# Pacing of the GpSimd indirect row scatters to x_buf and y_buf by their completion semaphores

A Trainium2 kernel in raw Bass, reviewed for correctness before it was run.

## The reference

~~~python
import numpy as np
import jax
import jax.numpy as jnp
def _softmax(x, axis=-1):
    return jax.nn.softmax(x, axis=axis)
def _gelu(x):
    return jax.nn.gelu(x, approximate=True)
def _silu(x):
    return jax.nn.silu(x)
def _sigmoid(x):
    return jax.nn.sigmoid(x)
def _layernorm(x, axis=-1, eps=1e-05):
    m = jnp.mean(x, axis=axis, keepdims=True)
    v = jnp.var(x, axis=axis, keepdims=True)
    return (x - m) / jnp.sqrt(v + eps)
def _scatter_add(tgt, idx, src, axis=0):
    return tgt.at[idx].add(src)
def _segment_sum(src, seg, n):
    return jax.ops.segment_sum(src, seg, n)
kernel_name = 'mk_seq_postln_d1_jaxref_r4_9dc92a'
def setup_inputs(seed: int=0):
    np.random.seed(seed)
    _w = jnp.asarray
    def _L0_attn_setup():
        import jax, jax.numpy as jnp
        import numpy as np
        D_MODEL = 256
        D_STATE = 64
        EXPAND = 2
        D_INNER = D_MODEL * EXPAND
        DT_RANK = 32
        B, L = (4, 1024)
        key = jax.random.key(seed)
        ks = jax.random.split(key, 8)
        s = lambda fan_in: 1.0 / np.sqrt(fan_in)
        return {'x': jax.random.normal(ks[0], (B, L, D_MODEL), dtype=jnp.float32), 'W_in': jax.random.uniform(ks[1], (2 * D_INNER, D_MODEL), minval=-s(D_MODEL), maxval=s(D_MODEL)), 'conv_w': jax.random.uniform(ks[2], (D_INNER, 1, 4), minval=-s(4), maxval=s(4)), 'conv_b': jax.random.uniform(ks[3], (D_INNER,), minval=-s(4), maxval=s(4)), 'W_x': jax.random.uniform(ks[4], (DT_RANK + 2 * D_STATE, D_INNER), minval=-s(D_INNER), maxval=s(D_INNER)), 'W_dt': jax.random.uniform(ks[5], (D_INNER, DT_RANK), minval=-s(DT_RANK), maxval=s(DT_RANK)), 'b_dt': jax.random.uniform(ks[6], (D_INNER,), minval=-s(DT_RANK), maxval=s(DT_RANK)), 'W_out': jax.random.uniform(ks[7], (D_MODEL, D_INNER), minval=-s(D_INNER), maxval=s(D_INNER))}
    _L0_attn_in = _L0_attn_setup()
    def _L0_ffn_setup():
        import jax, jax.numpy as jnp
        import numpy as np
        E = 16
        K = 4
        NG = 4
        TG = 2
        SCALE = 2.5
        NORM_TOPK = True
        H = 256
        I = 128
        SH_I = I * 2
        B, S = (2, 512)
        key = jax.random.key(seed)
        ks = jax.random.split(key, 9)
        def w(k, shape, fan_in):
            return jax.random.normal(k, shape, jnp.float32) * (1.0 / np.sqrt(fan_in))
        return {'hidden_states': jax.random.normal(ks[0], (B, S, H), jnp.float32), 'gate_w': w(ks[1], (E, H), H), 'gate_bias': jnp.zeros((E,), jnp.float32), 'Wg': w(ks[2], (E, I, H), H), 'Wu': w(ks[3], (E, I, H), H), 'Wd': w(ks[4], (E, H, I), I), 'Ws_g': w(ks[5], (SH_I, H), H), 'Ws_u': w(ks[6], (SH_I, H), H), 'Ws_d': w(ks[7], (H, SH_I), SH_I)}
    _L0_ffn_in = _L0_ffn_setup()
    _d = {'L0_attn_x': _L0_attn_in['x'], 'L0_attn_W_in': _L0_attn_in['W_in'], 'L0_attn_conv_w': _L0_attn_in['conv_w'], 'L0_attn_conv_b': _L0_attn_in['conv_b'], 'L0_attn_W_x': _L0_attn_in['W_x'], 'L0_attn_W_dt': _L0_attn_in['W_dt'], 'L0_attn_b_dt': _L0_attn_in['b_dt'], 'L0_attn_W_out': _L0_attn_in['W_out'], 'L0_ffn_gate_w': _L0_ffn_in['gate_w'], 'L0_ffn_gate_bias': _L0_ffn_in['gate_bias'], 'L0_ffn_Wg': _L0_ffn_in['Wg'], 'L0_ffn_Wu': _L0_ffn_in['Wu'], 'L0_ffn_Wd': _L0_ffn_in['Wd'], 'L0_ffn_Ws_g': _L0_ffn_in['Ws_g'], 'L0_ffn_Ws_u': _L0_ffn_in['Ws_u'], 'L0_ffn_Ws_d': _L0_ffn_in['Ws_d']}
    _x0 = _d['L0_attn_x']
    _d['L0_attn_x'] = jax.random.normal(jax.random.fold_in(jax.random.key(seed), 1), (2, 2048, 256), dtype=_x0.dtype)
    del _x0
    return _d
def reference(L0_attn_x, L0_attn_W_in, L0_attn_conv_w, L0_attn_conv_b, L0_attn_W_x, L0_attn_W_dt, L0_attn_b_dt, L0_attn_W_out, L0_ffn_gate_w, L0_ffn_gate_bias, L0_ffn_Wg, L0_ffn_Wu, L0_ffn_Wd, L0_ffn_Ws_g, L0_ffn_Ws_u, L0_ffn_Ws_d):
    def _L0_attn_ref(x, W_in, conv_w, conv_b, W_x, W_dt, b_dt, W_out):
        import jax, jax.numpy as jnp
        import numpy as np
        D_MODEL = 256
        D_STATE = 64
        EXPAND = 2
        D_INNER = D_MODEL * EXPAND
        DT_RANK = 32
        B, L = (4, 1024)
        Bsz, Lseq, _ = x.shape
        d_inner = W_in.shape[0] // 2
        shortcut = x
        xz = jnp.einsum('bld,ed->ble', x, W_in)
        xs, z = (xz[..., :d_inner], xz[..., d_inner:])
        xc = jax.lax.conv_general_dilated(xs.transpose(0, 2, 1), conv_w, (1,), [(3, 0)], dimension_numbers=('NCH', 'OIH', 'NCH'), feature_group_count=d_inner)
        xc = jax.nn.silu(xc + conv_b[None, :, None]).transpose(0, 2, 1)
        xp = jnp.einsum('ble,fe->blf', xc, W_x)
        dt = xp[..., :DT_RANK]
        a = jax.nn.softplus(jnp.einsum('blr,er->ble', dt, W_dt) + b_dt)
        y = xc * a
        out = jnp.einsum('ble,de->bld', y * jax.nn.silu(z), W_out)
        return out + shortcut
    def _L0_ffn_ref(hidden_states, gate_w, gate_bias, Wg, Wu, Wd, Ws_g, Ws_u, Ws_d):
        import jax, jax.numpy as jnp
        import numpy as np
        E = 16
        K = 4
        NG = 4
        TG = 2
        SCALE = 2.5
        NORM_TOPK = True
        H = 256
        I = 128
        SH_I = I * 2
        B, S = (2, 512)
        x = hidden_states
        b, s, h = x.shape
        n = b * s
        xf = x.reshape(n, h)
        logits = xf @ gate_w.T
        scores = jax.nn.sigmoid(logits)
        sfc = scores + gate_bias
        epg = E // NG
        grp = sfc.reshape(n, NG, epg)
        g_scores = jax.lax.top_k(grp, 2)[0].sum(-1)
        _, gidx = jax.lax.top_k(g_scores, TG)
        gmask = jax.nn.one_hot(gidx, NG, dtype=sfc.dtype).sum(1)
        emask = jnp.repeat(gmask, epg, axis=1)
        masked = jnp.where(emask > 0, sfc, -jnp.inf)
        _, topk_idx = jax.lax.top_k(masked, K)
        topk_w = jnp.take_along_axis(scores, topk_idx, axis=1)
        if K > 1 and NORM_TOPK:
            topk_w = topk_w / (topk_w.sum(-1, keepdims=True) + 1e-20)
        topk_w = topk_w * SCALE
        cw = (jax.nn.one_hot(topk_idx, E, dtype=topk_w.dtype) * topk_w[..., None]).sum(1)
        hg = jnp.einsum('nh,eih->nei', xf, Wg)
        hu = jnp.einsum('nh,eih->nei', xf, Wu)
        act = jax.nn.silu(hg) * hu
        y = jnp.einsum('nei,ne,ehi->nh', act, cw, Wd)
        shared = jax.nn.silu(xf @ Ws_g.T) * (xf @ Ws_u.T) @ Ws_d.T
        y = y + shared
        return (x + y.reshape(b, s, h)).astype(hidden_states.dtype)
    x = L0_attn_x
    x = _layernorm(x + _L0_attn_ref(x, L0_attn_W_in, L0_attn_conv_w, L0_attn_conv_b, L0_attn_W_x, L0_attn_W_dt, L0_attn_b_dt, L0_attn_W_out), axis=-1)
    x = _layernorm(x + _L0_ffn_ref(x, L0_ffn_gate_w, L0_ffn_gate_bias, L0_ffn_Wg, L0_ffn_Wu, L0_ffn_Wd, L0_ffn_Ws_g, L0_ffn_Ws_u, L0_ffn_Ws_d), axis=-1)
    return x
_drawn_inputs = setup_inputs
def setup_inputs(seed=0):
    import zlib
    import numpy as np
    out = dict(_drawn_inputs(seed))
    spreads = {'L0_ffn_gate_bias': (0.0, 0.1)}
    factors = {'L0_attn_W_x': 6.592, 'L0_attn_W_dt': 6.322, 'L0_attn_b_dt': 5.03}
    for name, (base, spread) in spreads.items():
        noise = np.random.default_rng([zlib.crc32(name.encode()), seed]).standard_normal(out[name].shape)
        drawn = base * np.exp(spread * noise) if base else spread * noise
        out[name] = jnp.asarray(drawn.astype(out[name].dtype))
    for name, factor in factors.items():
        out[name] = (out[name] * factor).astype(out[name].dtype)
    return out
~~~

## The kernel before

This version passed the check below.

Parts that the change does not touch are left out, as marked.

~~~python
import concourse.bass as bass
from concourse import mybir
from contextlib import ExitStack
P = 128
F32 = mybir.dt.float32
F32R = mybir.dt.float32r
BF16 = mybir.dt.bfloat16
I32 = mybir.dt.int32
ALU = mybir.AluOpType
ACT = mybir.ActivationFunctionType
AX_X = mybir.AxisListType.X
EPS = 1e-5
SCALE = 2.5
TOP = 4
GROUPS_KEPT = 2
CAP_STEP = 2e38
RSQRT_MAGIC = float(0x5F3759DF)
EXP_MAX = 2.0 ** 60
def mamba_moe(nc, x_tok, x_T, w_in_T, conv_w, conv_b, w_x_T, w_dt_T, b_dt, w_out_T,
              gate_w_T, gate_bias, wg_T, wu_T, wd_T, ws_g_T, ws_u_T, ws_d_T, out, seq_len):
    N, D = x_tok.shape
    DI = w_in_T.shape[1] // 2
    R = w_dt_T.shape[0]
    TAPS = conv_w.shape[2]
    E, _, I = wg_T.shape
    SH = ws_d_T.shape[0]
    T = 512
    NT = N // T
    SUB = T // P
    KD, KI, KS = D // P, DI // P, SH // P
    NG = 4
    EG = E // NG
    ROW = D + 2 * E
    HALVES = 2
    HT = NT // HALVES
    CAP = N + P
    IDLE = E * CAP
    RING = 4
    EARLY = (HT * T * TOP - E * (P - 1)) // P // (SUB * RING) * SUB * RING
    NTILES = -(-(N * TOP + E * (P - 1)) // P // (SUB * RING)) * SUB * RING
    LISTED = (EARLY, NTILES - EARLY)
    CUTS = (2, 3)
    WHOLE = NT - HT + 1
    CLASSES = WHOLE + len(CUTS) + 1
    HALO = TAPS - 1
    x_buf = nc.dram_tensor("x_buf", (IDLE + P, ROW), F32).ap()
    y_buf = nc.dram_tensor("y_buf", (TOP * N, D), F32).ap()
    gu_hi_buf = nc.dram_tensor("gu_hi_buf", (P, E * KD * 2 * I), F32).ap()
    d_hi_buf = nc.dram_tensor("d_hi_buf", (P, E * D), F32).ap()
    with ExitStack() as ctx:
        def sb(name, shape, dt=F32, scope=ctx):
            return scope.enter_context(nc.sbuf_tensor(name, shape, dt))
        def sem(name):
            return ctx.enter_context(nc.semaphore(name))
        psum = ctx.enter_context(nc.psum_tensor("psum", [P, 8, T], F32))
# ... lines 56 to 61 left out
        LEAD = 1
# ... lines 63 to 73 left out
        NSEG = CLASSES * E
# ... lines 75 to 81 left out
        NORMED = 20
# ... lines 83 to 94 left out
        KDT = 3 * R + 2
        WCOLS = 1024
# ... lines 97 to 152 left out
        ROWS = len(row)
# ... lines 154 to 161 left out
        IDS = 2 * RING
# ... lines 163 to 169 left out
        EARLY_OUT = [*y_out, *(y_pair[n][:, i, :, :] for n in range(2) for i in range(2))]
        LATE_OUT = [*(row_flat[n][:, 0:SUB * D].rearrange("p (b d) -> p b d", d=D) for n in range(2)), *y_out]
# ... lines 172 to 175 left out
        LATE_IN = SUB * HT // 2
# ... lines 177 to 211 left out
        TABLE_STEPS = (17, 29)
# ... lines 213 to 215 left out
        NQ = NTILES // SUB
        MOST_TILES = (N * TOP + E * (P - 1)) // P
# ... lines 218 to 230 left out
        EQS = EARLY // SUB
        HQ = quads_done((HT - 1) * T)
        NB = NTILES // SUB // RING
        HG = HT + 1
        assert EQS < HQ and NT - HG >= 2
        def half_of(j, u):
            return int((j if isinstance(j, int) else j.min_val) * RING + u >= HQ)
        def each_quad(iteration):
            for q in range(NQ):
                iteration(0, q)
        BESIDE = SUB * HG
        HALF_QUADS = (22, 23, 25, 26, 28, 29, 31, 32, 34, 35)
        SUM_QUADS = (22, 24, 25, 27, 28, 30, 31, 33, 34, 35)
        PAIRS_LOADED = (24, 25, 27, 28, 30, 31, 33, 34)
        BLOCK_PAIRS = BESIDE // 2
        LATE_BLOCKS = range(SUB * HG, SUB * NT)
        MOST_BLOCKS, LAST_BLOCKS = LATE_BLOCKS[:-SUB], LATE_BLOCKS[-SUB:]
        UNPAIRED = MOST_BLOCKS[7:8]
        PAIRED = [b for b in LATE_BLOCKS if b not in UNPAIRED]
        PICKED = {q: [b for b in reversed(LAST_BLOCKS) if quads_done((b + 1) * P) > q] for q in range(NQ - 2, NQ)}
        SENT = NQ - len(PICKED)
        assert [len(v) for v in PICKED.values()] == [2, 1]
        FIRST_NORM, EARLY_NORMED = 29, 8
        NORMS = ((0, EARLY_NORMED), (EARLY_NORMED, BESIDE), (BESIDE, SUB * (NT - 1)), (SUB * (NT - 1), SUB * NT))
        SLOTS = (0, EARLY_NORMED, 0, SUB * (NT - 1) - BESIDE)
        NORM_FIRST = {NQ - 2: (3, 4), NQ - 1: (4, 7)}
        NORM_BEHIND = {NQ - 5: (0, 1), NQ - 4: (1, 2), NQ - 3: (2, 3), NQ - 1: (7, 8)}
        assert all(a + n[1] - n[0] <= NORMED for a, n in zip(SLOTS, NORMS))
        assert 2 * sum(q < FIRST_NORM for q in SUM_QUADS[1:]) >= EARLY_NORMED
        ACT_NORMED = SUB * NT - 2
        STORED = ((0, 8), (8, 14), (14, 20), (20, 24), (24, 28))
        STORES = len(STORED) + 2
        RINGS = (len(EARLY_OUT), len(LATE_OUT))
        def out_slot(q):
            return q % RINGS[0] if q < HQ else (q - HQ) % RINGS[1]
        def out_buffer(q):
            return (EARLY_OUT if q < HQ else LATE_OUT)[out_slot(q)]
        def y_left(eng, q):
            if q < 0:
                return
            h = half_of(0, q)
            at_least(eng, f"y_sent{out_slot(q)}_{h}", 16 * SUB * ((q - HQ * h) // RINGS[h] + 1))
        def out_free(eng, q):
            if q < HQ:
                y_left(eng, q - RINGS[0])
            elif q < HQ + 2:
                at_least(eng, "table_done", 4)
                at_least(eng, f"sent{q - HQ}", 16 * SUB * TOP * len(range(q - HQ, NT, ROWS)))
            elif q < HQ + RINGS[1]:
                for early in range(HQ - RINGS[0], HQ):
                    if EARLY_OUT[out_slot(early)] is LATE_OUT[out_slot(q)]:
                        y_left(eng, early)
            else:
                y_left(eng, q - RINGS[1])
        def results_sent(eng, h, end):
            for b in range(RINGS[h]):
                at_least(eng, f"y_sent{b}_{h}", 16 * SUB * len(range(HQ * h + b, min(end, SENT), RINGS[h])))
        def pick_of(q, n):
            at = tiles_in[:, q - SENT, :, :].rearrange("p b r -> p (b r)")
# ... lines 290 to 294 left out
        GU_COLS, D_COLS = KD * 2 * I, D
        GU_PIECES, PIECES = E * GU_COLS // WCOLS, (E * GU_COLS + E * D_COLS) // WCOLS
# ... lines 297 to 302 left out
        RAW_FIRST = E // 2
        PIECES_OF = [(0, 1, 2, 3), (4, 5, 6, 7), (8,), (9,), (10,), (11,)] + [()] * (NT - 6)
        assert sum(map(len, PIECES_OF)) == PIECES
        UP = slice(0, 2)
        def x_turned(q, k):
            return psum[:, 2 if k == 0 else 1 if q == 0 else 5, :]
        TABLE_TILE = HT + 2
        GU_FREE, D_FREE = (5, 13), 8
        LATE_RANKS, LATE_SIZES, LATE_TABLE = 0, 3, 5
        SETTLED = 5
        PADS_AT = (7, 8, 9, 10)
        HALO_STEPS = 5
        PAIRS = KI // 2
        def x_bank(c):
            return c % 2
        DT_BANK = 2
        SPARE_BANK = 6
        SUM_BANK = 3
        SUM_BANKS = ((2, 5), (0, 1), (SUM_BANK, 4))
        assert all(a < b for a, b in zip(SUM_QUADS[:-1], HALF_QUADS[1:])) and LATE_TABLE + 1 < HALF_QUADS[0]
        def dt_bank(t, c):
            if c < 2:
                return 4 + c
            return c - 2 if t == NT - 1 else 4 + c if t == 0 else 2 + c
        def z_bank(c):
            return 2 + c % 2
# ... lines 329 to 333 left out
        def _(sp_):
# ... lines 335 to 364 left out
            for e in range(E):
                for i, w in enumerate((wg_T, wu_T)):
                    sp_.dma_start(raw_gu[:, e, :, i * I:(i + 1) * I],
                                  w[e, :, :].rearrange("(k p) i -> p k i", p=P)) \
                       .then_inc(s["raw_in0" if e < RAW_FIRST else "raw_in1"], 16)
            for e in range(0, E, SUB):
                sp_.dma_start(raw_d[:, e:e + SUB, :], wd_T[e:e + SUB, :, :].rearrange("e p d -> p e d")) \
                   .then_inc(s["raw_in1"], 16)
            def keep_high(i):
                at_least(sp_, "w_high", i + 1)
                if i < GU_PIECES:
                    to = gu_hi_buf[:, i * WCOLS:(i + 1) * WCOLS]
                else:
                    to = d_hi_buf[:, (i - GU_PIECES) * WCOLS:(i - GU_PIECES + 1) * WCOLS]
                sp_.dma_start(to, w_hi_now[:, :].bitcast(F32)).then_inc(s["w_stored"], 16)
# ... lines 380 to 382 left out
            EQ = E // SUB
            def rows_sent(tiles):
                for i in range(ROWS):
                    at_least(sp_, f"sent{i}", 16 * SUB * TOP * len(range(i, tiles, ROWS)))
            load_x(2)
            for t in range(NT - 1):
# ... lines 389 to 404 left out
            def load_gu(first, end):
                sp_.dma_start(ew_gu_hi[:, first:end, :, :].rearrange("p e k i -> p (e k i)").bitcast(F32),
                              gu_hi_buf[:, first * GU_COLS:end * GU_COLS]).then_inc(s["gu_hi_in"], 16)
            def load_d(first, end):
                sp_.dma_start(ew_d_hi[:, first:end, :].rearrange("p e d -> p (e d)").bitcast(F32),
                              d_hi_buf[:, first * D_COLS:end * D_COLS]).then_inc(s["d_hi_in"], 16)
            def load_weights_up():
                at_least(sp_, "w_stored", 16 * PIECES)
                load_gu(0, GU_FREE[0])
                at_least(sp_, "m_done", KI * NT)
                at_least(sp_, "wx_mm", NT)
                load_gu(GU_FREE[0], GU_FREE[1])
                at_least(sp_, "wdt_mm", KI * NT)
                at_least(sp_, "w_low", PIECES)
                load_gu(GU_FREE[1], E)
            def load_weights_down():
                at_least(sp_, "wout_mm", 2 * NT)
                at_least(sp_, "sent2", 16 * SUB * TOP * len(range(2, NT, ROWS)))
                load_d(D_FREE, E)
                at_least(sp_, "sgu_mm", KS * NT)
                load_d(0, D_FREE)
            def load_pair(i):
                if i == 0:
                    results_sent(sp_, 0, HQ)
                results_sent(sp_, 1, quads_done((2 * i // SUB + 1) * T))
                at_least(sp_, f"pair_used{i % 2}", i // 2)
                for b in range(2):
                    sp_.dma_start(y_pair[i % 2][:, b, :, :], y_buf.rearrange("(n p k) d -> p n k d", k=TOP, p=P)
                                  [:, 2 * i + b, :, :]).then_inc(s[f"pair_in{i % 2}"], 16)
            def load_tiles(j, u):
                q, slot, turn, _ = quad(j, u)
                if isinstance(q, int) and q == EQS:
                    at_least(sp_, "pads_out", 16 * (1 + E))
                    rows_sent(NT)
                    at_least(sp_, "table_done", 4)
                if is_first(j, u - 2):
                    load_weights_up()
                at_least(sp_, "y_id_done", 2 * SUB * (q - RING + 1))
                at_least(sp_, "t_mm", KD * (q - RING + 1))
                for i, first in enumerate(table_values(sp_, tile_at, q, IDLE)[:tiles_of(q)]):
                    sp_.dma_start(tiles_in[:, slot, i, :], x_buf[bass.ds(first, P), :]) \
                       .then_inc(s[f"tile_in{slot}"], 16)
                if q in PAIRS_LOADED:
                    load_pair(PAIRS_LOADED.index(q))
                if q == RING - 1:
                    load_weights_down()
                for g in range(EQ):
                    if PADS_AT[g] == q:
                        at_least(sp_, "pad_at_done", 1)
                        pads(g)
            each_quad(load_tiles)
            def load_late(blocks):
                for b in blocks:
                    u = late_slot(b)
                    sp_.dma_start(y_in[u][:, :, :], y_buf.rearrange("(n p k) d -> p n k d", k=TOP, p=P)
                                  [:, b, :, :]).then_inc(s[f"y_in{u}"], 16)
            for i in range(len(PAIRS_LOADED), BLOCK_PAIRS):
                load_pair(i)
            def store(first, end):
                at_least(sp_, "o_done", end)
                sp_.dma_start(out.rearrange("(n p) d -> p n d", p=P)[:, first:end, :],
                              res[:, first:end, :]).then_inc(s["stored"], 16)
            at_least(sp_, "gu_mm", NQ)
            for g in range(HG, NT - 1):
                results_sent(sp_, 1, quads_done((g + 1) * T))
                load_late(range(SUB * g, SUB * (g + 1)))
            for first, end in zip((0, *CUTS), (*CUTS, SUB)):
                results_sent(sp_, 1, quads_done((NT - 1) * T + end * P))
                load_late(LAST_BLOCKS[first:end])
            for b in LAST_BLOCKS[0:2]:
                at_least(sp_, f"y_in{late_slot(b)}", 16)
            for first, end in STORED:
                store(first, end)
            at_least(sp_, "o_done_dve", SUB * NT - ACT_NORMED)
            sp_.dma_start(out.rearrange("(n p) d -> p n d", p=P)[:, ACT_NORMED:, :],
                          res[:, ACT_NORMED:, :]).then_inc(s["stored"], 16)
            at_least(sp_, "stored", 16 * STORES)
        @block.gpsimd
        def _(pool):
            nc.gpsimd.memset(ident[:, :], 0.0).then_inc(s["pool_set"], 1)
            pool.wait_ge(s["pool_set"], 1)
            nc.gpsimd.affine_select(out=ident[:, :], in_=ident[:, :], compare_op=ALU.not_equal, fill=1.0,
                                    base=0, pattern=[[-1, P]], channel_multiplier=1).then_inc(s["id_ready"], 1)
            nc.gpsimd.memset(tri[:, :], 1.0).then_inc(s["pool_set"], 1)
            pool.wait_ge(s["pool_set"], 2)
            nc.gpsimd.affine_select(out=tri[:, :], in_=tri[:, :], compare_op=ALU.is_gt, fill=0.0,
                                    base=0, pattern=[[1, P]], channel_multiplier=-1).then_inc(s["tri_ready"], 1)
            nc.gpsimd.memset(ones[:, :], 1.0).then_inc(s["ones_ready"], 1)
            nc.gpsimd.memset(before[:, :, :], 1.0).then_inc(s["pool_set"], 1)
            pool.wait_ge(s["pool_set"], 3)
            nc.gpsimd.affine_select(out=before[:, :, :], in_=before[:, :, :], compare_op=ALU.is_gt, fill=0.0,
                                    base=0, pattern=[[1, NG], [-1, NG]], channel_multiplier=0) \
                     .then_inc(s["before_ready"], 1)
            nc.gpsimd.iota(tok_row[:, :], pattern=[[TOP * (P - 1), SUB]], base=-1, channel_multiplier=TOP,
                           allow_small_or_imprecise_dtypes=True).then_inc(s["const_ready"], 1)
            nc.gpsimd.iota(counts[:, 0, :], pattern=[[CAP, E]], base=0, channel_multiplier=0,
                           allow_small_or_imprecise_dtypes=True).then_inc(s["const_ready"], 1)
            nc.gpsimd.iota(tile_no[:, :], pattern=[[0, 1]], base=0, channel_multiplier=1,
                           allow_small_or_imprecise_dtypes=True).then_inc(s["const_ready"], 1)
            nc.gpsimd.memset(pad_row[:, 0:D + E], 0.0)
            nc.gpsimd.memset(pad_row[:, D + E:ROW], float(TOP * N)).then_inc(s["pad_ready"], 1)
            def halo(t):
                n = HALO_STEPS * t
                at_least(pool, "halo_in", KI * t)
                at_least(pool, "halo_added", PAIRS * t)
                nc.gpsimd.tensor_tensor(halo_kept[:, :, :], halo_x[:, :, :],
                                        keep[:, bass.ds(t, 1)].unsqueeze(2).to_broadcast([P, KI, HALO]),
                                        ALU.mult).then_inc(s["halo_step"], 1)
                at_least(pool, "halo_step", n + 1)
                for h, k in ((halo_3, 0), (halo_2, 1), (halo_1, 2)):
                    nc.gpsimd.tensor_tensor(h[:, :, :], halo_kept[:, :, k:HALO],
                                            taps[:, :, k:k + 1].to_broadcast([P, KI, HALO - k]), ALU.mult) \
                             .then_inc(s["halo_step"], 1)
                at_least(pool, "halo_step", n + 3)
                nc.gpsimd.tensor_tensor(halo_3[:, :, 0:2], halo_3[:, :, 0:2], halo_2[:, :, :], ALU.add) \
                         .then_inc(s["halo_step"], 1)
                at_least(pool, "halo_step", n + HALO_STEPS)
                nc.gpsimd.tensor_tensor(halo_3[:, :, 0:1], halo_3[:, :, 0:1], halo_1[:, :, :], ALU.add) \
                         .then_inc(s["halo_done"], 1)
            def gate_product(t, chunks):
                at_least(pool, "wout_mm", 2 * t)
                for c in chunks:
                    at_least(pool, "xc_done", KI * t + c + 1)
                    at_least(pool, "z_evac", KI * t + c + 1)
                    nc.gpsimd.tensor_tensor(m[:, c, :], xc[:, c, :], zs[:, c, :], ALU.mult).then_inc(s["m_done"], 1)
            def send(t, blocks=range(SUB)):
                at_least_alone(pool, "routed", t + 1)
                at_least_alone(pool, "x1_done", SUB * (t + 1))
                for b in blocks:
                    for k in range(TOP):
                        nc.gpsimd.indirect_dma_start(
                            out=x_buf, out_offset=bass.IndirectOffsetOnAxis(ap=row_id[t % ROWS][:, b, k:k + 1], axis=0),
                            in_=row[t % ROWS][:, b, :], in_offset=None).then_inc(s[f"sent{t % ROWS}"], 16)
            pool.wait_ge(s["keep_one"], 2)
            pool.wait_ge(s["keep_ready"], N // seq_len)
            pool.wait_ge(s["consts_in"], 32)
            halo(0)
            gate_product(0, range(0, 2))
            halo(1)
            at_least(pool, "x_lo_done", 2)
            gate_product(0, range(2, KI))
            def first_tile():
                at_least(pool, "norm_ready", 1)
                gate_product(1, range(0, 2))
                halo(2)
            def tile(t):
                at_least(pool, "y_done", PAIRS * t + 1)
                gate_product(t, range(2, KI))
                if t > 2:
                    send(t - 3, range(3, SUB))
                if t > 1:
                    send(t - 2, range(0, 1))
                if t == NT - 2:
                    return
                at_least(pool, "norm_ready", t + 1)
                gate_product(t + 1, range(0, 2))
                if t > 1:
                    send(t - 2, range(1, 2))
                halo(t + 2)
                if t > 1:
                    send(t - 2, range(2, 3))
            def last_tile(t):
                send(t - 3, range(1, 2))
                at_least(pool, "norm_ready", t)
                gate_product(t, range(0, KI))
                send(t - 3, range(2, SUB))
                send(t - 2)
                send(t - 1)
                send(t)
            first_tile()
            for t in range(1, NT - 1):
                tile(t)
            last_tile(NT - 1)
            def send_results(j, u):
                q, slot, turn, par = quad(j, u)
                if q >= SENT:
                    return
                y_sent = out_buffer(q)
                at_least_alone(pool, "y_evac", q + 1)
                at_least_alone(pool, "y_id_done", 2 * (SUB * q + tiles_of(q)))
                for i in range(tiles_of(q)):
                    nc.gpsimd.indirect_dma_start(
                        out=y_buf, out_offset=bass.IndirectOffsetOnAxis(ap=y_ids[:, q % IDS, i:i + 1], axis=0),
                        in_=y_sent[:, i, :], in_offset=None, bounds_check=TOP * N - 1, oob_is_err=False) \
                      .then_inc(s[f"y_sent{out_slot(q)}_{half_of(j, u)}"], 16)
            at_least(pool, "wout_mm", 2 * NT)
            nc.gpsimd.iota(token_no[:, :], pattern=[[1, P]], base=LAST_BLOCKS[-1] * P, channel_multiplier=0,
                           allow_small_or_imprecise_dtypes=True).then_inc(s["token_no_ready"], 1)
            each_quad(send_results)
        def split_mm(pe, o, w_hi, w_lo, v_hi, v_lo, start, stop):
            pe.matmul(o, w_hi, v_hi, start=start, stop=False)
            pe.matmul(o, w_hi, v_lo, start=False, stop=False)
            return pe.matmul(o, w_lo, v_hi, start=False, stop=stop)
        @block.tensor
        def _(pe):
            def project(o, t, j):
                for k in range(KD):
                    mm = split_mm(pe, o, win_hi[:, k, j * P:(j + 1) * P], win_lo[:, k, j * P:(j + 1) * P],
                                  x_hi[:, k, :], x_lo[:, k, :], k == 0, k == KD - 1)
                return mm
            def x_proj(t, c):
                if c == 0:
                    at_least(pe, "x_lo_done", t + 1)
                at_least(pe, "conv_step", HALO * (KI * t + c - 1))
                project(psum[:, x_bank(c), :], t, c).then_inc(s["x_mm"], 1)
            def z_proj(t, c):
                if c == 0:
                    at_least(pe, "dt_lo", t)
                elif c == 1:
                    at_least(pe, "gate_sum", t - 1)
                    at_least(pe, "routed", t - 2)
                else:
                    at_least(pe, "z_evac", KI * t + c - 1)
                project(psum[:, z_bank(c), :], t, KI + c).then_inc(s["z_mm"], 1)
            def dt_in(t):
                at_least(pe, "z_evac", KI * t + KI - 1)
                at_least(pe, "dt_lo", t)
                for c in range(KI):
                    at_least(pe, "xc_done", KI * t + c + 1)
                    mm = pe.matmul(psum[c * R:(c + 1) * R, DT_BANK, :], wx[:, c, :], xc[:, c, :],
                                   start=True, stop=True)
                mm.then_inc(s["wx_mm"], 1)
            def dt_total(t):
                at_least(pe, "dt_kept", t + 1)
                pe.matmul(psum[0:3 * R, DT_BANK, :], add_parts[:, :], dt_parts, start=True, stop=True) \
                  .then_inc(s["dt_sum"], 1)
            def dt_out(t, chunks):
                at_least(pe, "dt_lo", t + 1)
                at_least(pe, "x1T_l", KD * t)
                for c in chunks:
                    if c == 2 and 0 < t < NT - 1:
                        at_least(pe, "sp_done", PAIRS * t + 1)
                    elif c == 2 and t > 0:
                        at_least(pe, "conv_step", HALO * KI * NT)
                        at_least(pe, "halo_in", KI * NT)
                    pe.matmul(psum[:, dt_bank(t, c), :], wdt[:, c * P:(c + 1) * P], dt[:, :],
                              start=True, stop=True).then_inc(s["wdt_mm"], 1)
            def out_proj_by_pairs(t):
                if 0 < t < NT - 1:
                    at_least(pe, "sp_done", PAIRS * (t + 1))
                for i in range(PAIRS):
                    at_least(pe, "y_done", PAIRS * t + i + 1)
                    for b in range(SUB):
                        o = psum[:, 4 + b // 2, (b % 2) * D:(b % 2 + 1) * D]
                        for c in (2 * i, 2 * i + 1):
                            mm = pe.matmul(o, m[:, c, b * P:(b + 1) * P], wout[:, c, :], start=c == 0 and b % 2 == 0,
                                           stop=c == KI - 1 and b % 2 == 1)
                        if b % 2 and i == PAIRS - 1:
                            mm.then_inc(s["wout_mm"], 1)
            def first_transposes():
                for b in range(SUB):
                    at_least(pe, "x1_done", b + 1)
                    for k in range(KD):
                        mm = pe.transpose(psum[:, 4 + k, b * P:(b + 1) * P], row[0][:, b, k * P:(k + 1) * P], ident[:, :])
                        if b == SUB - 1:
                            mm.then_inc(s["xt_mm"], 1)
            def transposes(t):
                at_least(pe, "x1_done", SUB * (t + 1))
                for k in range(KD):
                    for b in range(SUB):
                        mm = pe.transpose(psum[:, 4 + k, b * P:(b + 1) * P], row[t % ROWS][:, b, k * P:(k + 1) * P], ident[:, :])
                    mm.then_inc(s["xt_mm"], 1)
            def gate(t):
                if t == 0:
                    pe.wait_ge(s["gw_h"], 1)
                    pe.wait_ge(s["gw_l"], 1)
                at_least(pe, "x1T_l", KD * (t + 1))
                at_least(pe, "z_evac", KI * min(t + 2, NT))
                if t == NT - 1:
                    at_least(pe, "routed", t)
                o = psum[0:2 * E, 3, :]
                for k in range(KD):
                    pe.matmul(o, gw_split[:, k, :], x1T_hi[:, k, :], start=k == 0, stop=False)
                    mm = pe.matmul(o, gw_split[:, k, :], x1T_lo[:, k, :], start=False, stop=k == KD - 1)
                mm.then_inc(s["logit_mm"], 1)
            def gate_turn(t):
                at_least(pe, "logit_out", t + 1)
                for b in range(SUB):
                    mm = pe.transpose(psum[:, 3, b * 2 * E:(b + 1) * 2 * E], logits[:, b * P:(b + 1) * P],
                                      ident[0:2 * E, 0:2 * E])
                mm.then_inc(s["gate_mm"], 1)
            def shared_up(t, i):
                at_least(pe, "res_done", 2 * t)
                at_least(pe, "h_done", KS * t + i)
                for j in range(2):
                    c = slice(j * SH + i * P, j * SH + (i + 1) * P)
                    for k in range(KD):
                        mm = split_mm(pe, psum[:, 6 + j, :], wsgu_hi[:, k, c], wsgu_lo[:, k, c],
                                      x1T_hi[:, k, :], x1T_lo[:, k, :], k == 0, k == KD - 1)
                mm.then_inc(s["sgu_mm"], 1)
            def ranks(t, logits_read):
                at_least(pe, "sel_done", t + 1)
                at_least(pe, "routed", t)
                at_least(pe, "gate_sum", logits_read)
                first, end = 2 * SUB * E, (3 * SUB + 1) * E
                pe.matmul(psum[:, 3, first:end], tri[:, :], sel_5[:, :, :].rearrange("p b e -> p (b e)"),
                          start=True, stop=False)
                for b in range(SUB):
                    mm = pe.matmul(psum[:, 3, first + (b + 1) * E:end].rearrange("p (b e) -> p b e", e=E), ones[:, :],
                                   sel[:, b:b + 1, :].to_broadcast([P, SUB - b, E]), start=False, stop=b == SUB - 1)
                if t == NT - 1:
                    at = end
                    for b in range(CUTS[-1]):
                        n = sum(cut > b for cut in CUTS)
                        mm = pe.matmul(psum[:, 3, at + (len(CUTS) - n) * E:at + len(CUTS) * E]
                                       .rearrange("p (b e) -> p b e", e=E), ones[:, :],
                                       sel[:, b:b + 1, :].to_broadcast([P, n, E]), start=b == 0, stop=b == CUTS[-1] - 1)
# ... lines 712 to 866 left out
            def iteration(j, u):
# ... lines 868 to 873 left out
                if q >= 1:
                    down(j, u - 1, tile_experts(q - 1))
                experts = tile_experts(q + 1) if q + 1 < NQ else None
                if q == NQ - 1:
                    residuals(MOST_BLOCKS[0:2])
# ... lines 879 to 919 left out
            def late_sums(blocks):
                for b in blocks:
                    u = late_slot(b)
                    if b in UNPAIRED:
                        at_least(pe, f"y_in{u}", 16)
                    else:
                        at_least(pe, "y_paired", PAIRED.index(b) + 1)
                    rows = TOP if b in UNPAIRED else TOP // 2
                    for k in range(rows):
                        mm = pe.matmul(sum_of(b // SUB, b % SUB), ident[:, :], y_in[u][:, k, :], start=False,
# ... lines 930 to 942 left out
        def _(act):
            A = nc.scalar.activation
# ... lines 945 to 988 left out
            def normalize(t):
                at_least(act, "norm_ready", t + 1)
                at_least(act, f"sent{t % ROWS}", 16 * SUB * TOP * (t // ROWS))
                at_least(act, "res_done", 2 * (t - ROWS + 1))
                for b in range(SUB):
                    A(row[t % ROWS][:, b, 0:D], xtok[:, b, :], ACT.Identity, bias=shift[:, b:b + 1],
                      scale=rstd[:, b:b + 1]).then_inc(s["x1_done"], 1)
            def x1T_high(t):
# ... lines 997 to 1015 left out
            def weights_high(i):
                if i < RAW_FIRST * GU_COLS // WCOLS:
                    at_least(act, "raw_in0", 16 * 2 * RAW_FIRST)
                else:
                    at_least(act, "raw_in1", 16 * (2 * (E - RAW_FIRST) + E // SUB))
                at_least(act, "w_stored", 16 * i)
# ... lines 1022 to 1038 left out
            def tile(t, more=True):
# ... lines 1040 to 1052 left out
                silu_z(t + 1, range(1, 2))
                for i in PIECES_OF[t][1:2] if t < 2 else PIECES_OF[t]:
                    weights_high(i)
                shared_silu(t - 1, 1)
# ... lines 1057 to 1141 left out
            def out_norm(k, first, end):
                at_least(act, "o_ready", k + 1)
                for b in range(first, end):
                    g, i, first = b // SUB, b % SUB, NORMS[k][0]
                    A(res[:, b, :], sum_of(g, i) if g >= HG else res[:, b, :], ACT.Identity,
                      bias=o_shift[k % 2][:, b - first:b - first + 1],
                      scale=o_rstd[k % 2][:, b - first:b - first + 1]).then_inc(s["o_done"], 1)
            def iteration(j, u):
# ... lines 1150 to 1154 left out
                if q < SETTLED:
# ... lines 1156 to 1158 left out
                    result_rows(j, u)
                else:
                    result_rows(j, u)
                    if q in NORM_FIRST:
# ... lines 1163 to 1197 left out
        def _(dve):
            V = nc.vector
# ... lines 1200 to 1242 left out
            def conv_tap(t, c, d):
                n = HALO * (KI * t + c)
                if d == 1:
                    at_least(dve, "x_evac", KI * t + c + 1)
                    at_least(dve, "halo_in", KI * t + c + 1)
                else:
                    at_least(dve, "conv_step", n + d - 1)
                V.scalar_tensor_tensor(xc[:, c, d:T], psum[:, x_bank(c), 0:T - d],
# ... lines 1251 to 1326 left out
            def residual_half(t, h):
                at_least(dve, "x1_done", SUB * (t + 1))
                at_least(dve, "sd_mm", 2 * t + h + 1)
                V.scalar_tensor_tensor(res[:, bass.ds(t * SUB + 2 * h, 2), :], row[t % ROWS][:, 2 * h:2 * h + 2, 0:D], 2.0,
                                       psum[:, 6 + h, :].rearrange("p (b d) -> p b d", d=D),
                                       ALU.mult, ALU.add).then_inc(s["res_done"], 1)
# ... lines 1333 to 1452 left out
            def weights_to_rows(t):
                at_least(dve, f"sent{t % ROWS}", 16 * SUB * TOP * (t // ROWS))
                seen("route_step")
                mark(V.scalar_tensor_tensor(row[t % ROWS][:, :, D:D + E], wsel[:, :, :], SCALE,
                                            nabove[:, :].unsqueeze(2).to_broadcast([P, SUB, E]),
                                            ALU.mult, ALU.mult), "route_step")
            def slots_to_rows(t):
                at_least(dve, f"sent{t % ROWS}", 16 * SUB * TOP * (t // ROWS))
                seen("route_step")
                mark(V.scalar_tensor_tensor(row[t % ROWS][:, :, D + E:ROW], slots[:, :, :], float(TOP * T * t),
                                            tok_row[:, :].unsqueeze(2).to_broadcast([P, SUB, E]),
                                            ALU.add, ALU.add), "route_step")
# ... lines 1465 to 1492 left out
            def place_ids(t):
                seen("place_step")
                V.tensor_scalar(row_id[t % ROWS][:, :, :], pos8[:, :, 0:TOP], 1.0, None, ALU.subtract).then_inc(s["routed"], 1)
            def place(t):
                place_rank(t)
# ... lines 1498 to 1533 left out
            def second_sizes():
                V.tensor_copy(pad_at[:, :], counts[0:1, NT, :]).then_inc(s["pad_at_done"], 1)
                at_least(dve, "table_mm", 1)
                at_least(dve, "sent0", 16 * SUB * TOP * len(range(0, NT, ROWS)))
                then(V.memset(taken[:, 0:LEAD], 0.0))
                then(V.tensor_scalar(taken[:, LEAD:LEAD + 2 * E], list_ends[:, :], float(EARLY), None, ALU.min))
# ... lines 1540 to 1611 left out
            def tile(t, more=True):
# ... lines 1613 to 1693 left out
                if t < 2:
                    weights_low(PIECES_OF[t][1])
                else:
                    for i in PIECES_OF[t]:
                        weights_low(i)
# ... lines 1699 to 2026 left out
_ORDER = ("x_tok x_T w_in_T conv_w conv_b w_x_T w_dt_T b_dt w_out_T gate_w_T gate_bias "
          "wg_T wu_T wd_T ws_g_T ws_u_T ws_d_T").split()
def kernel(L0_attn_x, L0_attn_W_in, L0_attn_conv_w, L0_attn_conv_b, L0_attn_W_x, L0_attn_W_dt, L0_attn_b_dt,
# ... lines 2030 to 2059 left out
    for name in _ORDER:
        a = np.ascontiguousarray(laid[name])
        arrays[f"in_{name}"] = a
        args.append(nc.dram_tensor(f"in_{name}", a.shape, mb.dt.from_np(a.dtype), kind="ExternalInput").ap())
    out = nc.dram_tensor("out_dram", x.shape, mb.dt.from_np(x.dtype), kind="ExternalOutput").ap()
# ... lines 2065 to 2068 left out
~~~

## The change

The GpSimd queue issues every indirect scatter of the kernel: token rows into `x_buf`, then expert results into `y_buf`. The change bounds how many are outstanding. Before each scatter the queue waits until the one four places earlier has landed, so at most four are in flight. `rows_landed` and `results_landed` derive the count from the existing `sent*` and `y_sent*_*` semaphores, and the first result quad chains onto the last row block.

~~~diff
--- before.py
+++ after.py
@@ -526,13 +526,23 @@
                 for c in chunks:
                     at_least(pool, "xc_done", KI * t + c + 1)
                     at_least(pool, "z_evac", KI * t + c + 1)
                     nc.gpsimd.tensor_tensor(m[:, c, :], xc[:, c, :], zs[:, c, :], ALU.mult).then_inc(s["m_done"], 1)
+            def rows_landed(t, b, k):
+                if t >= 0:
+                    at_least(pool, f"sent{t % ROWS}", 16 * (TOP * (SUB * (t // ROWS) + b) + k))
+            def results_landed(q, k):
+                if q < 0:
+                    rows_landed(NT - 1, SUB - 1, k)
+                else:
+                    h = half_of(0, q)
+                    at_least(pool, f"y_sent{out_slot(q)}_{h}", 16 * (SUB * ((q - HQ * h) // RINGS[h]) + k))
             def send(t, blocks=range(SUB)):
                 at_least_alone(pool, "routed", t + 1)
                 at_least_alone(pool, "x1_done", SUB * (t + 1))
                 for b in blocks:
                     for k in range(TOP):
+                        rows_landed(*((t, b - 1) if b else (t - 1, SUB - 1)), k + 1)
                         nc.gpsimd.indirect_dma_start(
                             out=x_buf, out_offset=bass.IndirectOffsetOnAxis(ap=row_id[t % ROWS][:, b, k:k + 1], axis=0),
                             in_=row[t % ROWS][:, b, :], in_offset=None).then_inc(s[f"sent{t % ROWS}"], 16)
             pool.wait_ge(s["keep_one"], 2)
@@ -582,8 +592,9 @@
                 y_sent = out_buffer(q)
                 at_least_alone(pool, "y_evac", q + 1)
                 at_least_alone(pool, "y_id_done", 2 * (SUB * q + tiles_of(q)))
                 for i in range(tiles_of(q)):
+                    results_landed(q - 1, i + 1)
                     nc.gpsimd.indirect_dma_start(
                         out=y_buf, out_offset=bass.IndirectOffsetOnAxis(ap=y_ids[:, q % IDS, i:i + 1], axis=0),
                         in_=y_sent[:, i, :], in_offset=None, bounds_check=TOP * N - 1, oob_is_err=False) \
                       .then_inc(s[f"y_sent{out_slot(q)}_{half_of(j, u)}"], 16)
~~~

## The check

The check is the build for the chip, then a run in the instruction-level simulator with its race detector on. The run must end, and the outputs must be finite and agree with the reference within bounds. The ways it can end:

A. it passes
B. a data race: two accesses to the same memory (SBUF, PSUM or DRAM) that nothing orders, a PSUM bank conflict among them
C. a semaphore race: a wait that different increments can meet, or an increment or clear that is not ordered with a wait and can change what the wait sees
D. deadlock or hang: instructions wait on each other for ever, whether the build finds the cycle, the simulator stops, or the run times out
E. NaN or inf turns up in an output or on the way
F. wrong values: finite, but they differ from the reference by more than the check allows
G. a read of memory that was never written or still holds another tile's data, or an access out of bounds
H. the build refuses the kernel: no space, an operand or instruction that the hardware rules do not allow, or a check of the builder such as low-precision accumulation
I. the chip stops the program with an error

## The review, before the run

Sizes: N=4096, T=512, NT=8, SUB=4, TOP=4, E=16. That gives NTILES=144, NQ=36, MOST_TILES=143 and SENT=34. The names `sent0` to `sent2` point to ROWS=3.

**Issue order, safe.** The sends run (0,0),(0,1),(0,2) in `tile(2)` and (0,3),(1,0),(1,1),(1,2) in `tile(3)`. They continue so until `tile(6)` ends with (3,3),(4,0). `last_tile` sends (4,1), (4,2..3), then tiles 5, 6 and 7. The order is strictly by block, so "previous block, same k" is always four scatters back.

**Row counts, reachable.** `16 * (TOP * (SUB * (t // ROWS) + b) + k)` is 16 times the number of scatters issued on `sent{t % ROWS}` up to and including the one meant. The first block is skipped by `if t >= 0`. Quad 0 waits on `sent1` for 16·45 to 16·48. Tiles 1, 4 and 7 issue 48 scatters there.

**Result counts, reachable.** `(q - HQ * h) // RINGS[h]` is the turn `y_left` uses. Every quad below SENT has four full tiles, since 4·34=136 is below 143. At q=HQ the previous quad takes half 0 and its own ring, so the name and base are right.

**Deadlock, not seen.** Each wait names scatters already issued by the same queue. Their completion needs nothing that GpSimd does later. GpSimd blocks longer before `gate_product` and `halo`, but no cycle forms.

**Data, unchanged.** No buffer, index or access pattern moves. Reuse of `row`, `row_id`, `y_ids` and the output buffers is still ordered by the old waits. Numerics, banks and initialisation are untouched.

**Which increments meet a wait: least trusted.** In the shown code, waits on shared DMA semaphores are for totals. `weights_to_rows` waits `16 * SUB * TOP * (t // ROWS)`, and tile t's scatters cannot start until that tile is routed. `y_left` waits for whole quads, and a slot's next quad is issued only after its buffer was freed. `raw_in0` and `raw_in1` are separate, and `tile_in{slot}`, `pair_in` and `y_in{u}` are per slot. No later DMA can fill those counts.

The new waits are for partial counts. Scatter (0,1,0) waits `sent0 >= 16`. At that point (0,0,0), (0,0,1), (0,0,2) and (0,0,3) are all issued on `sent0` with no wait between them. Together they owe 64 increments. Any one of them, or a mix of their engines' increments, can bring 16.

The next scatter, (0,1,1), waits for 32. Then (0,0,1..3) and (0,1,0) may be in flight, and (0,0,0) is proven complete only if scatters finish in issue order.

The result side repeats this. `results_landed(q - 1, i + 1)` asks for 16·(4·turn+1) on a slot whose four scatters are all outstanding. Only k=4 at a block or quad boundary asks for everything issued on that semaphore.

The Trainium skill, "DMA: Bandwidth & Descriptors", says sixteen engines finish independently. It adds that two in-flight DMAs on one semaphore can satisfy a wait meant for the first, and that sharing a queue does not order completions.

As a pure throttle the count still bounds outstanding work, so no value would change. A detector that requires a wait to have one possible set of increments would still reject the first such wait. It passes only if scatters on one queue are modelled as completing in order, or if ambiguous waits are tolerated when no data depends on them. The per-slot semaphores elsewhere suggest neither leniency is relied on.

A sound form would give each of the four in-flight positions its own semaphore, or wait only for totals.

Chances: A 0.29, B 0.03, C 0.60, D 0.04, E 0.005, F 0.01, G 0.005, H 0.015, I 0.005.

Forecast: C.

## The result

The version failed with a semaphore race.

~~~text
SemaphoreRace: Pool (I-1647) waits for semaphore $178 sent0 >= 16, which can be met by Pool (I-1625) (incremented it to 16) and also by Pool (I-1634) (incremented it to 64): on hardware the wait may pass after either.
~~~

## The repair

A later version passed the same check. Against the failing version:

~~~diff
--- before.py
+++ after.py
@@ -521,36 +521,31 @@
                 at_least(pool, "halo_step", n + HALO_STEPS)
                 nc.gpsimd.tensor_tensor(halo_3[:, :, 0:1], halo_3[:, :, 0:1], halo_1[:, :, :], ALU.add) \
                          .then_inc(s["halo_done"], 1)
             def gate_product(t, chunks):
                 at_least(pool, "wout_mm", 2 * t)
                 for c in chunks:
                     at_least(pool, "xc_done", KI * t + c + 1)
                     at_least(pool, "z_evac", KI * t + c + 1)
                     nc.gpsimd.tensor_tensor(m[:, c, :], xc[:, c, :], zs[:, c, :], ALU.mult).then_inc(s["m_done"], 1)
-            def rows_landed(t, b, k):
-                if t >= 0:
-                    at_least(pool, f"sent{t % ROWS}", 16 * (TOP * (SUB * (t // ROWS) + b) + k))
-            def results_landed(q, k):
-                if q < 0:
-                    rows_landed(NT - 1, SUB - 1, k)
-                else:
-                    h = half_of(0, q)
-                    at_least(pool, f"y_sent{out_slot(q)}_{h}", 16 * (SUB * ((q - HQ * h) // RINGS[h]) + k))
             def send(t, blocks=range(SUB)):
                 at_least_alone(pool, "routed", t + 1)
                 at_least_alone(pool, "x1_done", SUB * (t + 1))
                 for b in blocks:
                     for k in range(TOP):
-                        rows_landed(*((t, b - 1) if b else (t - 1, SUB - 1)), k + 1)
                         nc.gpsimd.indirect_dma_start(
                             out=x_buf, out_offset=bass.IndirectOffsetOnAxis(ap=row_id[t % ROWS][:, b, k:k + 1], axis=0),
                             in_=row[t % ROWS][:, b, :], in_offset=None).then_inc(s[f"sent{t % ROWS}"], 16)
+            def send_behind(t, b, name, n):
+                at_least_alone(pool, name, n)
+                send(t, range(b, b + 1))
+            def quads_begun(q):
+                return min(q + (5 if q < 5 else 4 if q < NQ // 2 else 3), NQ)
             pool.wait_ge(s["keep_one"], 2)
             pool.wait_ge(s["keep_ready"], N // seq_len)
             pool.wait_ge(s["consts_in"], 32)
             halo(0)
             gate_product(0, range(0, 2))
             halo(1)
             at_least(pool, "x_lo_done", 2)
             gate_product(0, range(2, KI))
             def first_tile():
@@ -571,35 +566,46 @@
                 if t > 1:
                     send(t - 2, range(1, 2))
                 halo(t + 2)
                 if t > 1:
                     send(t - 2, range(2, 3))
             def last_tile(t):
                 send(t - 3, range(1, 2))
                 at_least(pool, "norm_ready", t)
                 gate_product(t, range(0, KI))
-                send(t - 3, range(2, SUB))
-                send(t - 2)
-                send(t - 1)
-                send(t)
+                send(t - 3, range(2, 3))
+                send_behind(t - 3, 3, "res_done", 2 * (t - 2) + 1)
+                send_behind(t - 2, 0, "y_done", PAIRS * t + 1)
+                send_behind(t - 2, 1, "h_done", KS * (t - 1) + 1)
+                send_behind(t - 2, 2, "ln_in", 2 * (t + 1))
+                send_behind(t - 2, 3, "norm_ready", t + 1)
+                send_behind(t - 1, 0, "x1T_l", KD * (t + 1))
+                send_behind(t - 1, 1, "t_l", 2 * KD)
+                send_behind(t - 1, 2, "e_mul", 1)
+                send_behind(t - 1, 3, "a_l", 1)
+                send_behind(t, 0, "res_done", 2 * (t + 1))
+                send_behind(t, 1, "a_l", 2)
+                send_behind(t, 2, "a_l", 3)
+                send_behind(t, 3, "e_mul", 4)
             first_tile()
             for t in range(1, NT - 1):
                 tile(t)
             last_tile(NT - 1)
             def send_results(j, u):
                 q, slot, turn, par = quad(j, u)
                 if q >= SENT:
                     return
                 y_sent = out_buffer(q)
                 at_least_alone(pool, "y_evac", q + 1)
                 at_least_alone(pool, "y_id_done", 2 * (SUB * q + tiles_of(q)))
                 for i in range(tiles_of(q)):
-                    results_landed(q - 1, i + 1)
+                    if i % 2 == 0:
+                        at_least_alone(pool, "a_l" if i else "e_mul", quads_begun(q))
                     nc.gpsimd.indirect_dma_start(
                         out=y_buf, out_offset=bass.IndirectOffsetOnAxis(ap=y_ids[:, q % IDS, i:i + 1], axis=0),
                         in_=y_sent[:, i, :], in_offset=None, bounds_check=TOP * N - 1, oob_is_err=False) \
                       .then_inc(s[f"y_sent{out_slot(q)}_{half_of(j, u)}"], 16)
             at_least(pool, "wout_mm", 2 * NT)
             nc.gpsimd.iota(token_no[:, :], pattern=[[1, P]], base=LAST_BLOCKS[-1] * P, channel_multiplier=0,
                            allow_small_or_imprecise_dtypes=True).then_inc(s["token_no_ready"], 1)
             each_quad(send_results)
         def split_mm(pe, o, w_hi, w_lo, v_hi, v_lo, start, stop):
~~~

## Which parts matter

Each of these was run through the same check:

- only the part of the repair at lines 544 to 544 (from `rows_landed(*((t, b - 1) if b else (t - 1, SUB - 1)), k + 1)`) of the failing version: failed with a semaphore race, as before
- only the part of the repair at lines 548 to 548 (from `pool.wait_ge(s["keep_one"], 2)`) of the failing version: failed with a semaphore race, as before
- the repair without its part at lines 530 to 538 (from `def rows_landed(t, b, k):`) of the failing version: passed the check
- the repair without its part at lines 580 to 583 (from `send(t - 3, range(2, SUB))`) of the failing version: passed the check

## Why

The fault is the pair of waits that the change adds, `rows_landed(...)` in `send` and `results_landed(q - 1, i + 1)` in `send_results`. Each asks a DMA semaphore for a partial count while several scatters that increment that same semaphore are outstanding.

The message can be counted out. A wait for 16 on `sent0` needs `16 * (TOP * (SUB * (t // ROWS) + b) + k)` to equal 16. That gives tile 0, block 0 and k=1. `send` makes this call before the first scatter of tile 0, block 1. The printed waits on `sent0` outside `rows_landed` are for multiples of 16·SUB·TOP = 256.

Block 0 of tile 0 is the first block sent. Its own call has t = -1, so `if t >= 0` skips it. Four scatters are therefore issued on `sent0` with no wait between them.

In the simulator they raise the count in four steps of 16, to 64. The message names the one that reached 16 and the one that reached 64. Nothing orders their completions, so any of the four, or a mix of their engines' increments, can bring the 16. The wait was meant for the first scatter alone.

The result side has the same shape. Quad 0's first wait is `sent1 >= 720` (45 scatters), while 48 have been issued there. Later quads wait for 16·(4·turn + 1) on a slot that may have four scatters outstanding.

The runs of parts decide which lines matter:

- Deleting only the call in `send` still failed with a semaphore race. The waits of `results_landed` are all that remains of the change, so they are faulty too. That run's message is not printed, so which wait it named is not known.
- Adding only `send_behind` and `quads_begun` still failed. They are definitions with no caller there.
- The repair that keeps the `rows_landed` and `results_landed` definitions passed. Uncalled, they are harmless.
- The repair that keeps the plain `send(t - 3, range(2, SUB))` to `send(t)` passed. The staged `send_behind` calls in `last_tile` are not needed for the check.

What removes the fault is deleting both calls. The kernel before the change is exactly that, helpers gone as well, and it passed. It also shows that the new `at_least_alone(pool, "a_l" if i else "e_mul", quads_begun(q))` is pacing and not part of the cure. The repair without that one line was not run.

Deleting the calls is a real cure: the ambiguous waits are gone, and the printed waits left on these semaphores ask for whole tiles or whole quads. It does not keep the bound of four scatters in flight. The new pacing holds GpSimd behind other semaphores' counts and names none of the scatters' own semaphores.

A repair that kept the bound could give each of the four in-flight positions its own semaphore (not run). The evidence does not settle whether the detector would accept that. It also does not settle whether either pacing helps speed.

## On a chip

By the skill page on DMA bandwidth and descriptors, in-flight DMAs that share a semaphore can satisfy a wait meant for the first, so on a chip the wait may pass before the scatter it names has landed. In the printed code nothing reads or reuses memory on the strength of these waits, because the older waits for whole tiles and quads still guard the buffers. As far as the printed code shows, the harm would be a looser limit than "at most four in flight", not wrong values; no chip run is shown.

## The review in hindsight

The review was right, and named the very wait that the tool reported. The deciding step was "Scatter (0,1,0) waits `sent0 >= 16`. At that point (0,0,0), (0,0,1), (0,0,2) and (0,0,3) are all issued on `sent0` with no wait between them." It separated reachable counts from unambiguous ones, and set the old waits for totals against the new partial ones. It also saw that "The result side repeats this", which the run without the `send` call bears out.

One detail is wrong: "Only k=4 at a block or quad boundary asks for everything issued on that semaphore." Inside a tile it does not. Before the fourth scatter of tile 0, block 1, the wait is for 64, while seven scatters have been issued on `sent0`. For rows the statement holds only at a tile boundary, where the next block uses another semaphore. This did not affect the forecast.

The 0.29 left for a pass rested on scatters of one queue being modelled as finishing in order, or on ambiguous waits being tolerated where no data depends on them. The skill page it cited already denies that order on hardware, and the tool's message shows that the wait was not tolerated.

## What to carry to other kernels

When a wait is added on a semaphore that DMAs increment, list every DMA on it that may be outstanding at the wait, including any that another engine may issue before the wait passes. If the wait asks for less than the total of all of them, another DMA's increments may meet it, even if all were issued from one queue, unless that DMA is issued only after the counted ones have been shown to have landed. This check judged a wait that only throttles, with no data behind it, the same way. Before deriving a new wait from an existing semaphore, check which increments can make up the new count; the semaphores here were laid out for totals.
